# A change to a kernel

A Trainium2 kernel in raw Bass. Each change is traced through the code before it is run; then its result is given, and at the end why.

## The inputs

From the reference program:

~~~python
kernel_name = 'mk_conv_attn_hybrid_d4_conv_nchw512_r4_17d616'
~~~

The reference program's inputs, by name, type and shape:

~~~text
x: float32 [8, 128, 16, 16]
L0_conv_Wb: float32 [16, 128]
L0_conv_Wc: float32 [16, 128]
L0_conv_Wd: float32 [128, 128]
L0_conv_gamma: float32 [1]
L1_conv_W_qkv: float32 [384, 128]
L1_conv_b_qkv: float32 [384]
L1_conv_W_proj: float32 [128, 128]
L1_conv_b_proj: float32 [128]
L2_ffn_Wg: float32 [128, 8]
L2_ffn_W1: float32 [8, 128, 512]
L2_ffn_b1: float32 [8, 512]
L2_ffn_W2: float32 [8, 512, 128]
L2_ffn_b2: float32 [8, 128]
L3_attn_rope_cos: float32 [512, 16]
L3_attn_rope_sin: float32 [512, 16]
L3_attn_W_q: float32 [128, 128]
L3_attn_W_k: float32 [128, 128]
L3_attn_W_v: float32 [128, 128]
L3_attn_W_o: float32 [128, 128]
L3_attn_q_norm_w: float32 [16]
L3_attn_k_norm_w: float32 [16]
L3_ffn_router: float32 [128, 8]
L3_ffn_shared_gate: float32 [128, 64]
L3_ffn_shared_up: float32 [128, 64]
L3_ffn_shared_down: float32 [64, 128]
L3_ffn_W_gate: float32 [8, 128, 64]
L3_ffn_W_up: float32 [8, 128, 64]
L3_ffn_W_down: float32 [8, 64, 128]
~~~

## The kernel

This version passes the check below. Parts that the changes do not touch are left out, as marked.

~~~python
from contextlib import ExitStack
import concourse.bass as bass
from concourse import mybir
from concourse.alu_op_type import AluOpType as ALU
F32 = mybir.dt.float32
BF16 = mybir.dt.bfloat16
I32 = mybir.dt.int32
U32 = mybir.dt.uint32
ACT = mybir.ActivationFunctionType
AX = mybir.AxisListType
P = 128
IMAGES = 8
N = 256
TOKENS = IMAGES * N
GROUPS = 4
W = TOKENS // GROUPS
TILES = W // P
PAIR = W // N
NT = N // P
HEADS, HD = 8, 16
SLOTS = 4
EXPERTS = 8
# ... lines 23 to 28 left out
class Signal:
    def __init__(self, sem, per, ahead):
        self.sem, self.per, self.ahead = sem, per, per if ahead else 0
    def after(self, turn, count=None):
        return turn * self.per + self.ahead + (self.per if count is None else count)
    def before(self, turn):
        return turn * self.per + self.ahead
class Chain:
    def __init__(self, eng, sem, idle=None):
        self.eng, self.sem, self.idle, self.count, self.base = eng, sem, idle, 0, 0
    def turn(self, i, steps):
        self.base, self.count = i * steps, 0
    def __call__(self, ins):
        ins.then_inc(self.sem, 1)
        self.count += 1
        self.eng.wait_ge(self.sem, self.base + self.count)
        if self.idle is not None:
            self.eng.sem_inc(self.idle, 1)
    def ended(self, steps):
        assert self.count == steps, f"a turn has {self.count} linked steps, not {steps}"
def kernel_body(nc, A, out):
    with ExitStack() as ctx:
        def sb(name, shape, dt=F32):
            return ctx.enter_context(nc.sbuf_tensor(name, shape, dt))
        def sem(name):
            return ctx.enter_context(nc.semaphore(name))
        def signal(name, per, ahead=False):
            return Signal(sem(name), per, ahead)
        bank = [ctx.enter_context(nc.psum_tensor(f"bank{k}", [P, 512], F32)) for k in range(8)]
        R = sb("R", [P, TOKENS])
        XN_C = sb("XN_C", [P, TOKENS])
        XN_T = sb("XN_T", [P, TOKENS])
        R_C = sb("R_C", [P, TOKENS])
        ident = sb("ident", [P, P])
# ... lines 63 to 80 left out
        Wg = sb("Wg", [P, EXPERTS])
# ... lines 82 to 91 left out
        router = sb("router", [P, EXPERTS])
        Wgate = sb("Wgate", [P, EXPERTS, EH])
        Wup = sb("Wup", [P, EXPERTS, EH])
        Wdown = sb("Wdown", [P, 4, P])
        Sgate = sb("Sgate", [P, EH])
        Sup = sb("Sup", [P, EH])
        Sdown = sb("Sdown", [EH, P])
        rows_f = sb("rows_f", [3 * EXPERTS, EXPERTS, EH])
        iota_i = sb("iota_i", [P, EXPERTS], I32)
        iota8 = sb("iota8", [P, EXPERTS])
        expert_rows = sb("expert_rows", [3 * EXPERTS, EXPERTS * EH], BF16)
        xs = sb("xs", [P, W])
        v_s = sb("v_s", [P, TILES, P])
        xT_s = sb("xT_s", [P, W])
        E_s = sb("E_s", [P, SLOTS, NT, N])
        ET_s = sb("ET_s", [P, SLOTS, 2, N])
        negmax = sb("negmax", [P, PAIR, HEADS, NT])
        rowsum = sb("rowsum", [P, PAIR, HEADS, NT])
        rinv = sb("rinv", [P, PAIR, HEADS, NT])
        o_raw = sb("o_raw", [P, 2, N])
        rx = sb("rx", [P, NT, 2, P])
        shift = sb("shift", [P, TILES])
        oT = sb("oT", [P, 2, N])
        q_s = o_raw[0:16, :, :].rearrange("p f n -> p (f n)")
# ... lines 116 to 122 stand in the diff
        gm = sb("gm", [P, PAIR, 2])
# ... lines 124 to 131 stand in the diff
        OUT = out.rearrange("b c h w -> c b (h w)")
        def hold(eng):
            eng.sem_inc(idle, 1)
        def rsqrt(on, link, a, n, fused=True):
            y, v, t = rstd[:, a:a + n], var[:, a:a + n], ntmp[:, a:a + n]
            if fused:
                for k in range(RSQRT):
                    newton_step(on, link, k, y, v, t)
                return
            newton_step(on, link, 0, y, v, t)
            for _ in range(3):
                link(on.tensor_tensor(t, y, y, ALU.mult))
                link(on.tensor_tensor(t, t, v, ALU.mult))
                link(on.tensor_scalar(t, t, -0.5, 1.5, ALU.mult, ALU.add))
                link(on.tensor_tensor(y, t, y, ALU.mult))
        RSQRT, RSQRT_POOL = 10, 13
        def newton_step(on, link, k, y, v, t):
            if k == 0:
                link(on.tensor_scalar(y.bitcast(I32), v.bitcast(I32), -0.5, float(0x5F3759DF), ALU.mult, ALU.add))
            elif k % 3 == 1:
                link(on.tensor_tensor(t, y, y, ALU.mult))
            elif k % 3 == 2:
                link(on.scalar_tensor_tensor(t, t, -0.5, v, ALU.mult, ALU.mult))
            else:
                link(on.scalar_tensor_tensor(y, t, 1.5, y, ALU.add, ALU.mult))
        def norm_step(dve, link, k, eps, tiles, done):
            a, n = tiles[0], len(tiles)
# ... lines 159 to 171 left out
            else:
# ... lines 173 to 175 left out
                ins.then_inc(done.sem, 1)
        NORM = 3 + RSQRT
        w_raw, w_c, w_l2, w_l3, w_pads = (sem(n) for n in (
# ... lines 179 to 181 left out
        with nc.Block() as block:
            @block.sync
            def _(sp):
# ... lines 185 to 191 left out
                sp.dma_start(wraw[32:32 + EXPERTS, 6, :], A["L2_ffn_b2"]).then_inc(w_raw, 16)
                for kind in range(2):
                    sp.dma_start(wraw[64 + kind:65 + kind, 6, :], A["L1_conv_b_qkv"][None, kind * P:(kind + 1) * P]).then_inc(w_raw, 16)
                sp.dma_start(gamma_all[:, :], A["L0_conv_gamma"][None, :].broadcast_to([P, 1])).then_inc(w_c, 16)
                sp.dma_start(bv_all[:, :], A["L1_conv_b_qkv"][None, 2 * P:3 * P].broadcast_to([P, P])).then_inc(w_c, 16)
                sp.dma_start(bp_all[:, :], A["L1_conv_b_proj"][None, :].broadcast_to([P, P])).then_inc(w_c, 16)
# ... lines 198 to 200 left out
                sp.dma_start(norm_w[:, 0, :], A["L3_attn_q_norm_w"][None, :].broadcast_to([P, HD])).then_inc(w_l3, 16)
                sp.dma_start(norm_w[:, 1, :], A["L3_attn_k_norm_w"][None, :].broadcast_to([P, HD])).then_inc(w_l3, 16)
                sp.dma_start(Wg[:, :], A["L2_ffn_Wg"]).then_inc(w_l2, 16)
                sp.dma_start(W1[:, :, :], A["L2_ffn_W1"].rearrange("e d f -> d e f")).then_inc(w_l2, 16)
                sp.dma_start(W2[:, :, :], A["L2_ffn_W2"].rearrange("e (q f) c -> f (e q) c", f=P)).then_inc(w_l2, 16)
                for n, name in enumerate(("L3_attn_W_q", "L3_attn_W_k", "L3_attn_W_v")):
                    sp.dma_start(Wqkv3[:, n * P:(n + 1) * P], A[name]).then_inc(w_l2, 16)
                for h in range(HEADS):
                    sp.dma_start(Wo3[32 * (h % SLOTS):32 * (h % SLOTS) + HD, h // SLOTS, :],
                                 A["L3_attn_W_o"][h * HD:(h + 1) * HD, :]).then_inc(w_l2, 16)
# ... lines 211 to 218 left out
            def _(pool):
# ... lines 220 to 247 left out
            def _(pe):
                pe.wait_ge(s_ident, 1)
                pe.wait_ge(w_raw, 9 * 16)
                pe.wait_ge(s_zero, 2)
                for n in range(5):
                    nc.tensor.transpose(bank[n][:, 0:P], wraw[:, n, :], ident[:, :]).then_inc(s_wT, 1)
                nc.tensor.transpose(bank[6][:, 0:P], wraw[:, 6, :], ident[:, :]).then_inc(s_wT, 1)
                pe.wait_ge(s_wp, 1)
                nc.tensor.transpose(bank[6][:, P:2 * P], bias_rows[:, :], ident[:, :]).then_inc(s_wT, 1)
                for half in range(2):
                    nc.tensor.transpose(bank[5][:, half * P:(half + 1) * P], Wp_raw[:, half, :], ident[:, :]).then_inc(s_wT, 1)
            @block.vector
            def _(dve):
# ... lines 261 to 294 left out
        s_S, s_nm, s_E = signal("l0_scores", 2), signal("l0_negmax", 2), signal("l0_exp", 4)
        s_ET, s_ETs, s_O = signal("l0_ET", 2), signal("l0_ET_stored", 2), signal("l0_O", 2)
        s_r, s_rc, s_mm, s_gm, s_done = (signal("l0_r", 1), signal("l0_r_c", 1), signal("l0_moments", 1),
                                         signal("l0_group_moments", 1), signal("l0_done", 1, True))
        s_link = sem("l0_steps")
        with nc.Block() as block:
            @block.sync
            def _(sp):
                with sp.Fori(0, GROUPS) as i:
                    sp.wait_ge(ps_d.sem, ps_d.before(i))
                    sp.dma_start(xs[:, :].rearrange("p (b n) -> p b n", n=N), X[:, bass.ds(i * PAIR, PAIR), :]).then_inc(x_in.sem, 16)
            @block.tensor
            def _(pe):
# ... lines 308 to 352 left out
            def _(act):
                with act.Fori(0, GROUPS) as i:
# ... lines 355 to 363 left out
                    for b in range(PAIR):
                        act.wait_ge(s_nm.sem, s_nm.after(i, b + 1))
                        for t in range(NT):
                            nc.scalar.activation(E_s[:, b, t, 0:N], bank[4 + b][:, t * N:(t + 1) * N], ACT.Exp,
                                                 bias=negmax[:, b, 0, t:t + 1],
                                                 accum_out=rowsum[:, b, 0, t:t + 1]).then_inc(s_E.sem, 1)
            @block.vector
            def _(dve):
                link = Chain(dve, s_link)
                STEPS = 9 + RSQRT
# ... lines 374 to 442 left out
        xs_in = [signal(f"l1_xs_in{b}", 16) for b in range(2)]
# ... lines 444 to 449 left out
        with nc.Block() as block:
            @block.sync
            def _(sp):
# ... lines 453 to 471 left out
            def _(pe):
                pe.sem_inc(p_v.sem, p_v.ahead)
                with pe.Fori(0, GROUPS // 2) as i:
                    for b in range(2):
                        pe.wait_ge(xs_in[b].sem, xs_in[b].after(i))
                        pe.wait_ge(a_qk.sem, a_qk.after(i, b - 1))
                        for kind in range(2):
                            nc.tensor.matmul(bank[3 * b + kind][:, :], Wqk1[:, kind, :], xs2[:, b, :],
                                             start=True, stop=True).then_inc(p_q.sem, 1)
                        pe.wait_ge(v_st.sem, v_st.after(i, b - 1))
                        for t in range(TILES):
                            ins = nc.tensor.matmul(bank[3 * b + 2][:, t * P:(t + 1) * P], xs2[:, b, t * P:(t + 1) * P],
                                                   WvT[:, :], start=True, stop=True)
                        ins.then_inc(p_v.sem, 1)
            @block.scalar
            def _(act):
                act.sem_inc(a_qk.sem, a_qk.ahead)
                with act.Fori(0, GROUPS // 2) as i:
                    for b in range(2):
                        act.wait_ge(s_c3.sem, s_c3.after(i, b - 1))
                        for kind in range(2):
                            act.wait_ge(p_q.sem, p_q.after(i, 2 * b + kind + 1))
                            ins = nc.scalar.activation(qk_f[:, b, kind, :], bank[3 * b + kind][:, :], ACT.Identity,
                                                       bias=bqk[:, kind:kind + 1], scale=HD ** -0.5 if kind == 0 else 1.0)
# ... lines 496 to 503 left out
            def _(dve):
                dve.sem_inc(s_c3.sem, s_c3.ahead)
                dve.sem_inc(v_st.sem, v_st.ahead)
                with dve.Fori(0, GROUPS // 2) as i:
                    for b in range(2):
                        dve.wait_ge(p_v.sem, p_v.after(i, b + 1))
                        nc.vector.tensor_tensor(vall[:, bass.ds((i * 2 + b) * W, W)].rearrange("p (t c) -> p t c", c=P),
                                                bank[3 * b + 2][:, :].rearrange("p (t c) -> p t c", c=P),
                                                bv_all[:, None, :].broadcast_to([P, TILES, P]), ALU.add).then_inc(v_st.sem, 1)
                        dve.wait_ge(s_c1.sem, s_c1.after(i, b + 1))
                        nc.vector.tensor_tensor(qk_f[:, b, :, :], qk_f[:, b, :, :], parts[:, b, 0, :, :], ALU.subtract).then_inc(s_r1.sem, 1)
                    for b in range(2):
                        dve.wait_ge(s_c2.sem, s_c2.after(i, b + 1))
                        nc.vector.tensor_tensor(parts[:, b, 2, :, :], qk_f[:, b, :, :], parts[:, b, 1, :, :], ALU.subtract).then_inc(s_c3.sem, 1)
            @block.gpsimd
            def _(pool):
                nc.gpsimd.memset(v_pad[:, :, :, :, :], 0.0).then_inc(s_vpad, 1)
                pool.wait_ge(s_vpad, 1)
        prep1.close()
        UNITS = PAIR * HEADS
        ET_LAG, PV_LAG = 2, 3
        ON_ACT = 8
# ... lines 526 to 536 left out
        def attention(name, windowed, Wp, qk_in):
            s_v = signal(name + "_v_padded", PAIR)
            s_S, s_nm, s_E = signal(name + "_scores", UNITS, True), signal(name + "_negmax", UNITS), signal(name + "_exp", UNITS)
            s_ET, s_PV = signal(name + "_ET", UNITS), signal(name + "_PV", UNITS, True)
            s_ETs, s_ETa = signal(name + "_ET_stored", UNITS - UNITS // ON_ACT), signal(name + "_ET_stored_act", UNITS // ON_ACT)
            s_o, s_rx, s_rT, s_oT, s_y = (signal(name + "_o", PAIR), signal(name + "_rinv_spread", PAIR), signal(name + "_rinvT", PAIR),
                                          signal(name + "_oT", PAIR), signal(name + "_y", PAIR))
            s_ri, s_mv, s_rs = signal(name + "_rinv", PAIR), signal(name + "_moments", PAIR), signal(name + "_rstd", PAIR)
            s_xn, s_xT, s_kept, s_done = (signal(name + "_xn", PAIR), signal(name + "_xnT", PAIR), signal(name + "_xn_kept", PAIR, True),
                                          signal(name + "_done", PAIR))
            s_link, s_link_p = sem(name + "_steps"), sem(name + "_pool_steps")
# ... lines 548 to 552 left out
            with nc.Block() as block:
                @block.sync
                def _(sp):
                    read_stack(sp, bass.ds(1, 1), 1, qk_in[1])
                    with sp.Fori(1, GROUPS) as i:
                        for b in range(PAIR):
                            sp.wait_ge(s_S.sem, s_S.after(i, (b - 1) * HEADS))
                            read_stack(sp, bass.ds(i * PAIR + b, 1), b, qk_in[b])
                @block.tensor
                def _(pe):
# ... lines 563 to 620 left out
                    def steps(i, s, new):
# ... lines 622 to 654 left out
                def _(act):
                    def steps(i, s, new):
                        r, image = s % HEADS, s // HEADS - 1
                        if r == NORMALISE and exists(i, image - 1):
                            b = (image - 1) % PAIR
                            act.wait_ge(s_rs.sem, s_rs.after(i, image))
                            for t in range(b * NT, (b + 1) * NT):
                                ins = nc.scalar.activation(xn_s[:, t * P:(t + 1) * P], r_s[:, t * P:(t + 1) * P], ACT.Identity,
                                                           bias=shift[:, t:t + 1], scale=rstd[:, t:t + 1])
# ... lines 664 to 673 left out
                        if new:
# ... lines 675 to 677 left out
                            for t in range(NT):
# ... lines 679 to 683 left out
                                ins = nc.scalar.activation(to, of,
                                                           ACT.Exp, bias=negmax[:, s // HEADS, s % HEADS, t:t + 1],
                                                           accum_out=rowsum[:, s // HEADS, s % HEADS, t:t + 1])
# ... lines 687 to 696 left out
                def _(dve):
                    link = Chain(dve, s_link)
                    STEPS = 3
                    def steps(i, s, new):
# ... lines 701 to 723 left out
                        if r == ADD and exists(i, image - 1):
# ... lines 725 to 727 left out
                            dve.wait_ge(s_kept.sem, s_kept.after(i, image - 1))
# ... lines 729 to 738 left out
                            dve.sem_inc(s_mv.sem, 1)
# ... lines 740 to 742 left out
                def _(pool):
                    link = Chain(pool, s_link_p, idle)
                    def pad(i, b):
                        pool.wait_ge(s_PV.sem, s_PV.after(i, (b - 1) * HEADS))
                        hold(pool)
                        nc.gpsimd.tensor_copy(v_pad[:, b, :, :, 0:HD],
                                              vall[:, bass.ds(i * W + b * N, N)].rearrange("p (t h d) -> p t h d", t=NT, d=HD)).then_inc(s_v.sem, 1)
# ... lines 750 to 757 left out
                    def rsqrt_image(i, image):
# ... lines 759 to 765 left out
                        nc.gpsimd.tensor_scalar(shift[:, a:a + NT], shift[:, a:a + NT], -1.0, None, ALU.mult).then_inc(s_rs.sem, 1)
                        link.ended(RSQRT_POOL + 2)
                    def keep(i, image):
                        b = image % PAIR
                        pool.wait_ge(s_xn.sem, s_xn.after(i, image + 1))
# ... lines 771 to 773 left out
                        nc.gpsimd.tensor_copy(R[:, bass.ds(i * W + image * N, N)], r_s[:, b * N:(b + 1) * N]).then_inc(s_kept.sem, 1)
                    pool.sem_inc(s_kept.sem, s_kept.ahead)
                    def turn(i):
                        pad(i, 0)
                        if exists(i, -2):
                            rsqrt_image(i, -2)
                        if exists(i, -1):
                            spread(i, -1)
                        if exists(i, -2):
                            keep(i, -2)
                        pad(i, 1)
                        if exists(i, -1):
                            rsqrt_image(i, -1)
                        spread(i, 0)
                        if exists(i, -1):
                            keep(i, -1)
                    turn(0)
                    with pool.Fori(1, GROUPS) as i:
                        turn(i)
                    rsqrt_image(GROUPS, -2)
                    spread(GROUPS, -1)
                    keep(GROUPS, -2)
                    rsqrt_image(GROUPS, -1)
                    keep(GROUPS, -1)
        attention("l1", False, Wp1, qk_in)
        layer2 = ctx.enter_context(ExitStack())
        def sb2(name, shape, dt=F32):
            return layer2.enter_context(nc.sbuf_tensor(name, shape, dt))
        PB = sb2("PB", [P, GROUPS * 2 * W])
# ... lines 803 to 926 stand in the diff
        D_LAG, RING, RING_G = 3, 4, 2
        Y_STORE, Y_TURN, ADD_Y, NORM_Y = D_LAG, 5, 7, 8
        XN_TURN, XN_KEEP = NORM_Y + NORM + 2, NORM_Y + NORM + 4
        def ff_turns(eng, steps):
            for s in range(FT):
                steps(0, s, True)
            with eng.Fori(1, GROUPS) as i:
                for s in range(FT):
                    steps(i, s, True)
            for s in range(XN_KEEP + 1):
                steps(GROUPS, s, False)
        with nc.Block() as block:
            @block.tensor
            def _(pe):
                def steps(i, s, new):
                    if new:
                        if exists(i, s - 4):
                            pe.wait_ge(s_z.sem, s_z.after(i, s - 3))
                        nc.tensor.matmul(bank[s % 4][:, :], W1[:, s // 4, s % 4 * P:(s % 4 + 1) * P],
                                         XN_C[:, bass.ds(i * W, W)], start=True, stop=True).then_inc(s_U.sem, 1)
                    f = s - D_LAG
                    if exists(i, f) and (new or f < 0):
# ... lines 949 to 958 left out
                    if s == XN_TURN and exists(i, -1):
                        pe.wait_ge(s_xn.sem, s_xn.after(i, 0))
                        for t in range(TILES):
                            ins = nc.tensor.transpose(bank[5][:, t * P:(t + 1) * P], xn_s[:, t * P:(t + 1) * P], ident[:, :])
                        ins.then_inc(s_xT.sem, 1)
                pe.wait_ge(w_l2, 20 * 16)
                ff_turns(pe, steps)
            @block.vector
            def _(dve):
                link = Chain(dve, s_link)
                STEPS = 2 + NORM
                def steps(i, s, new):
                    if new:
# ... lines 972 to 974 left out
                        nc.vector.tensor_tensor(z_s[:, s % RING, :].rearrange("p (w n) -> p w n", w=2),
                                                bank[s % 4][:, None, :].broadcast_to([P, 2, W]),
                                                PB[:, bass.ds(i * 2 * W, 2 * W)].rearrange("p (w n) -> p w n", w=2),
                                                ALU.mult).then_inc(s_z.sem, 1)
# ... lines 979 to 988 left out
            def _(act):
                def steps(i, s, new):
                    if s == Y_STORE and exists(i, -1):
                        act.wait_ge(s_D.sem, s_D.after(i, 0))
                        nc.scalar.activation(y_s[:, :], bank[7][:, :], ACT.Identity, bias=b2two[:, :]).then_inc(s_ys.sem, 1)
                    if new:
                        act.wait_ge(s_z.sem, s_z.after(i, s + 1))
                        if exists(i, s - RING_G):
                            act.wait_ge(s_h.sem, s_h.after(i, s - RING_G + 1))
                        nc.scalar.activation(g_s[:, s % RING_G, :], z_s[:, s % RING, :], ACT.Gelu,
                                             bias=b1[:, s:s + 1]).then_inc(s_g.sem, 1)
                    if s == XN_KEEP and exists(i, -1):
                        act.wait_ge(s_xT.sem, s_xT.after(i, 0))
                        hold(act)
                        nc.scalar.copy(XN_C[:, bass.ds(i * W - W, W)], bank[5][:, :])
                ff_turns(act, steps)
            @block.gpsimd
            def _(pool):
                def steps(i, s, new):
                    if new:
                        pool.wait_ge(s_g.sem, s_g.after(i, s + 1))
                        if exists(i, s - RING):
                            pool.wait_ge(s_D.sem, s_D.after(i, s - RING + 1))
                        nc.gpsimd.tensor_tensor(h_s[:, s % RING, :], g_s[:, s % RING_G, 0:W], g_s[:, s % RING_G, W:2 * W],
                                                ALU.add).then_inc(s_h.sem, 1)
                ff_turns(pool, steps)
# ... lines 1015 to 1025 left out
        xs_in = [signal(f"l3_xs_in{b}", 16) for b in range(2)]
# ... lines 1027 to 1033 left out
        s_link = sem("l3_prep_steps")
        with nc.Block() as block:
            @block.sync
            def _(sp):
# ... lines 1038 to 1056 left out
            def _(pe):
# ... lines 1058 to 1074 left out
            def _(act):
                act.sem_inc(s_st.sem, s_st.ahead)
                with act.Fori(0, GROUPS // 2) as i:
                    for b in range(2):
                        act.wait_ge(s_qp.sem, s_qp.after(i, b - 1))
                        for t in range(TILES):
                            act.wait_ge(s_proj.sem, s_proj.after(i, b * TILES + t + 1))
# ... lines 1082 to 1085 left out
                            nc.scalar.copy(vall[:, bass.ds((i * 2 + b) * W + t * P, P)], bank[t][:, 2 * P:3 * P]).then_inc(s_st.sem, 1)
                        act.wait_ge(s_qks.sem, s_qks.after(i, b + 1))
                        nc.scalar.activation(qa[:, b, :, :], qk3[:, b, :, :], ACT.Square).then_inc(s_sq.sem, 1)
                    for b in range(2):
                        act.wait_ge(s_out[b].sem, s_out[b].before(i))
# ... lines 1091 to 1094 left out
                    for b in range(2):
                        act.wait_ge(s_r1.sem, s_r1.after(i, b + 1))
                        nc.scalar.copy(parts3[:, b, 1, :, :], rest3[:, b, :, :]).then_inc(s_c2.sem, 1)
            @block.vector
            def _(dve):
                link = Chain(dve, s_link)
                STEPS = 3 + RSQRT
                for ahead in (s_qp, s_r1, s_c3):
                    dve.sem_inc(ahead.sem, ahead.ahead)
                with dve.Fori(0, GROUPS // 2) as i:
                    for b in range(2):
# ... lines 1106 to 1112 left out
                        nc.vector.tensor_tensor(flat, flat, rstd[:, 0:heads, None].broadcast_to([P, heads, HD]), ALU.mult).then_inc(s_rms.sem, 1)
# ... lines 1114 to 1121 left out
                        nc.vector.tensor_tensor(qp[:, b, :, :, :].rearrange("p t c (d h) -> p (t c) h d", h=HEADS),
                                                qa[:, b, :, :].rearrange("p t (c h d) -> p (t c) h d", c=2, d=HD),
                                                qb[:, b, :, :].rearrange("p t (c h d) -> p (t c) h d", c=2, d=HD), ALU.add).then_inc(s_qp.sem, 1)
                        link.ended(STEPS)
                    for b in range(2):
                        dve.wait_ge(s_c3.sem, s_c3.after(i, b - 1))
                        dve.wait_ge(s_c1.sem, s_c1.after(i, b + 1))
                        for kind in range(2):
                            ins = nc.vector.tensor_tensor(rest3[:, b, kind, :], bank[4 + 2 * b + kind][:, :], parts3[:, b, 0, kind, :], ALU.subtract)
                        ins.then_inc(s_r1.sem, 1)
                    for b in range(2):
                        dve.wait_ge(s_c2.sem, s_c2.after(i, b + 1))
                        nc.vector.tensor_tensor(parts3[:, b, 2, :, :], rest3[:, b, :, :], parts3[:, b, 1, :, :], ALU.subtract).then_inc(s_c3.sem, 1)
            @block.gpsimd
            def _(pool):
                H = HD // 2
                with pool.Fori(0, GROUPS // 2) as i:
                    for b in range(2):
                        pool.wait_ge(s_rms.sem, s_rms.after(i, b + 1))
                        for t in range(TILES):
                            x = qk3[:, b, t, :].rearrange("p (c h d) -> p c h d", c=2, d=HD)
                            y = qb[:, b, t, :].rearrange("p (c h d) -> p c h d", c=2, d=HD)
                            s = sinw[:, t % NT, :, None, :].broadcast_to([P, 2, HEADS, HD])
                            nc.gpsimd.tensor_tensor(y[:, :, :, 0:H], x[:, :, :, H:HD], s[:, :, :, 0:H], ALU.mult)
                            ins = nc.gpsimd.tensor_tensor(y[:, :, :, H:HD], x[:, :, :, 0:H], s[:, :, :, H:HD], ALU.mult)
# ... lines 1147 to 1156 stand in the diff
        wT = sb("wT", [PARTS * EXPERTS, TOKENS], BF16)
        s_lg, s_sh, s_pe, s_wp, s_wT, s_rT, s_rc = (sem("l3_" + n) for n in (
            "logits", "shifted", "router_exp", "weight_parts", "weightsT", "residualT", "residual_c"))
        s_link = sem("router_steps")
        with nc.Block() as block:
            @block.tensor
            def _(pe):
                for t in range(ALL):
                    ins = nc.tensor.matmul(bank[4][:, t * EXPERTS:(t + 1) * EXPERTS], XN_C[:, t * P:(t + 1) * P],
                                           router[:, :], start=True, stop=True)
                ins.then_inc(s_lg, 1)
                for t in range(ALL):
                    nc.tensor.transpose(bank[t // TILES][:, t % TILES * P:(t % TILES + 1) * P], R[:, t * P:(t + 1) * P],
                                        ident[:, :]).then_inc(s_rT, 1)
                pe.wait_ge(s_rc, GROUPS)
                pe.wait_ge(s_wp, 1)
                for t in range(ALL):
                    nc.tensor.matmul(bank[t // TILES][0:PARTS * EXPERTS, t % TILES * P:(t % TILES + 1) * P],
                                     w_parts[:, t, :, :], identb[:, :], start=True, stop=True).then_inc(s_wT, 1)
            @block.scalar
            def _(act):
                act.wait_ge(s_sh, 1)
                nc.scalar.activation(pr[:, 1, :, :], pr[:, 0, :, :], ACT.Exp).then_inc(s_pe, 1)
                for g in range(GROUPS):
                    act.wait_ge(s_rT, (g + 1) * TILES)
                    nc.scalar.copy(R_C[:, g * W:(g + 1) * W], bank[g][:, :]).then_inc(s_rc, 1)
                for g in range(GROUPS):
                    act.wait_ge(s_wT, (g + 1) * TILES)
                    nc.scalar.copy(wT[:, g * W:(g + 1) * W], bank[g][0:PARTS * EXPERTS, :])
            @block.vector
            def _(dve):
                link = Chain(dve, s_link)
                wide = [P, ALL, EXPERTS]
                dve.wait_ge(s_lg, 1)
                logits = bank[4][:, 0:ALL * EXPERTS].rearrange("p (t e) -> p t e", e=EXPERTS)
                link(nc.vector.tensor_reduce(best[:, 0, :], logits, AX.X, ALU.max))
                nc.vector.tensor_tensor(pr[:, 0, :, :], logits, best[:, 0, :, None].broadcast_to(wide), ALU.subtract).then_inc(s_sh, 1)
# ... lines 1194 to 1219 left out
        with nc.Block() as block:
            @block.tensor
            def _(pe):
                with pe.Fori(0, GROUPS) as i:
                    pe.wait_ge(s_sum.sem, s_sum.before(i))
                    for s in range(BLOCKS + 1):
                        if s < BLOCKS:
# ... lines 1227 to 1231 left out
                            for to, w, done in ((bank[s % 2], Wgate[:, 2 * s:2 * s + 2, :] if s < 4 else Sgate[:, :], s_G),
                                                (bank[2 + s % 2], Wup[:, 2 * s:2 * s + 2, :] if s < 4 else Sup[:, :], s_Up)):
                                nc.tensor.matmul(to[0:m, :], w, XN_C[:, bass.ds(i * W, W)], start=True, stop=True).then_inc(done.sem, 1)
# ... lines 1235 to 1247 left out
            def _(act):
                with act.Fori(0, GROUPS) as i:
                    for n in range(BLOCKS):
                        m = P if n < 4 else EH
                        act.wait_ge(s_G.sem, s_G.after(i, n + 1))
                        if n >= 2:
                            act.wait_ge(s_m.sem, s_m.after(i, n - 1))
                        nc.scalar.activation(a_s[0:m, n % 2, :], bank[n % 2][0:m, :], ACT.Silu).then_inc(s_si.sem, 1)
            @block.vector
            def _(dve):
# ... lines 1258 to 1278 left out
            def _(sp):
                sp.sem_inc(s_out.sem, s_out.ahead)
                with sp.Fori(0, GROUPS) as i:
                    sp.wait_ge(s_sum.sem, s_sum.after(i))
                    sp.dma_start(OUT[:, bass.ds(i * PAIR, PAIR), :], y_s[:, :].rearrange("p (b n) -> p b n", n=N)).then_inc(s_out.sem, 16)
                sp.wait_ge(s_out.sem, 16 * (GROUPS + 1))
# ... lines 1285 to 1304 left out
~~~

## The check

Each version is built for the chip and then run in the instruction-level simulator with its race detector on. The run must end, and the outputs must be finite and agree with the reference within bounds. A version can fail by a data race, a semaphore race, a deadlock, NaN or inf, wrong values, a read of memory that it has not written, or a refusal by the build. The simulator fills memory that was never written with NaN and refuses most reads of bytes that still belong to an earlier tile.

## Change 1, to the kernel above

~~~diff
--- before.py
+++ after.py
@@ -116,7 +116,6 @@
         k_s = oT[0:16, :, :].rearrange("p f n -> p (f n)")
         r_s = sb("r_s", [P, W])
         xn_s = sb("xn_s", [P, W])
-        xc_s = sb("xc_s", [P, W])
         stats = sb("stats", [P, TILES, 6])
         mv = sb("mv", [P, TILES, 2])
         mm_s = sb("mm_s", [P, PAIR, 2])
@@ -124,8 +123,8 @@
         var = sb("var", [P, 64])
         rstd = sb("rstd", [P, 64])
         ntmp = sb("ntmp", [P, 64])
-        top = sb("top", [P, TILES, 8])
-        gate = sb("gate", [P, 6, TILES])
+        top2 = sb("top2", [P, TOKENS // P, 8])
+        gate = sb("gate", [P, 5, TOKENS // P])
         y_s = sb("y_s", [P, W])
         idle = sem("idle")
         X = A["x"].rearrange("b c h w -> c b (h w)")
@@ -803,124 +802,193 @@
         z_s = sb2("z_s", [P, 4, 2 * W])
         g_s = sb2("g_s", [P, 2, 2 * W])
         h_s = sb2("h_s", [P, 4, W])
-        xs_in = signal("l2_xs_in", 16)
-        s_S, s_nm, s_E = signal("l2_scores", 2, True), signal("l2_negmax", 2), signal("l2_exp", 2)
-        s_ET, s_ETs, s_O = signal("l2_ET", 2), signal("l2_ET_stored", 2), signal("l2_O", 2)
-        s_xn, s_xT, s_xTs, s_xc = signal("l2_xn", 1), signal("l2_xnT", 1), signal("l2_xnT_stored", 1), signal("l2_xn_c", 1, True)
-        s_lg, s_gap, s_e, s_p = signal("l2_logits", 1), signal("l2_gap", 1), signal("l2_gate_exp", 1), signal("l2_gates", 1)
-        s_pb, s_done = signal("l2_gate_rows", 2), signal("l2_done", 2, True)
+        def is_image(i, n):
+            return not isinstance(i, int) or i * PAIR + n >= 0
+        def image_turns(eng, steps):
+            for i in range(2):
+                for s in range(PAIR):
+                    steps(i, s, True)
+            with eng.Fori(2, GROUPS) as i:
+                for s in range(PAIR):
+                    steps(i, s, True)
+            for s in range(3):
+                steps(GROUPS, s, False)
+        xs_in = [signal(f"l2_xs_in{b}", 16) for b in range(PAIR)]
+        s_S, s_nm, s_E = signal("l2_scores", PAIR, True), signal("l2_negmax", PAIR), signal("l2_exp", PAIR)
+        s_ET, s_ETs, s_O = signal("l2_ET", PAIR), signal("l2_ET_stored", PAIR), signal("l2_O", PAIR)
+        s_r, s_rs, s_xn, s_xT, s_kept, s_done = (signal("l2_" + n, PAIR) for n in ("r", "rstd", "xn", "xnT", "r_kept", "done"))
         s_link = sem("l2_steps")
         with nc.Block() as block:
             @block.sync
             def _(sp):
                 with sp.Fori(0, GROUPS) as i:
-                    sp.wait_ge(s_S.sem, s_S.before(i))
-                    sp.dma_start(xs[:, :], XN_C[:, bass.ds(i * W, W)]).then_inc(xs_in.sem, 16)
+                    for b in range(PAIR):
+                        sp.wait_ge(s_S.sem, s_S.after(i, b - 1))
+                        sp.dma_start(xs[:, b * N:(b + 1) * N], XN_C[:, bass.ds(i * W + b * N, N)]).then_inc(xs_in[b].sem, 16)
             @block.tensor
             def _(pe):
-                pe.sem_inc(s_S.sem, s_S.ahead)
-                with pe.Fori(0, GROUPS) as i:
-                    pe.wait_ge(xs_in.sem, xs_in.after(i))
-                    pe.wait_ge(s_done.sem, s_done.before(i))
-                    for b in range(PAIR):
+                def steps(i, s, new):
+                    if new:
+                        pe.wait_ge(xs_in[s].sem, xs_in[s].after(i))
+                        if is_image(i, s - 2):
+                            pe.wait_ge(s_E.sem, s_E.after(i, s - 1))
                         for t in range(NT):
-                            a = b * N + t * P
-                            ins = nc.tensor.matmul(bank[b][:, t * N:(t + 1) * N], xs[:, a:a + P], xs[:, b * N:(b + 1) * N],
+                            a = s * N + t * P
+                            ins = nc.tensor.matmul(bank[s][:, t * N:(t + 1) * N], xs[:, a:a + P], xs[:, s * N:(s + 1) * N],
                                                    start=True, stop=True)
                         ins.then_inc(s_S.sem, 1)
-                    for b in range(PAIR):
-                        pe.wait_ge(s_E.sem, s_E.after(i, b + 1))
+                    n = s - 1
+                    b = n % PAIR
+                    if is_image(i, n) and (new or n < 0):
+                        pe.wait_ge(s_E.sem, s_E.after(i, n + 1))
+                        if is_image(i, n - 2):
+                            pe.wait_ge(s_ETs.sem, s_ETs.after(i, n - 1))
                         for t in range(NT):
                             for kt in range(NT):
                                 ins = nc.tensor.transpose(bank[2 + b][:, kt * N + t * P:kt * N + (t + 1) * P],
                                                           E_s[:, b, t, kt * P:(kt + 1) * P], ident[:, :])
                         ins.then_inc(s_ET.sem, 1)
-                    for b in range(PAIR):
-                        pe.wait_ge(s_ETs.sem, s_ETs.after(i, b + 1))
+                    if is_image(i, s - 3) and (new or s < 3):
+                        n = s - 3
+                        pe.wait_ge(s_xn.sem, s_xn.after(i, n + 1))
+                        if is_image(i, n - 2):
+                            pe.wait_ge(s_done.sem, s_done.after(i, n - 1))
+                        for t in range(NT):
+                            a = n % PAIR * N + t * P
+                            ins = nc.tensor.transpose(bank[6 + n % PAIR][:, t * P:(t + 1) * P], xn_s[:, a:a + P], ident[:, :])
+                        ins.then_inc(s_xT.sem, 1)
+                    n = s - 1
+                    if is_image(i, n) and (new or n < 0):
+                        if is_image(i, n - 2):
+                            pe.wait_ge(s_r.sem, s_r.after(i, n - 1))
+                        pe.wait_ge(s_ETs.sem, s_ETs.after(i, n + 1))
                         for t in range(NT):
                             for kt in range(NT):
                                 ins = nc.tensor.matmul(bank[4 + b][:, t * P:(t + 1) * P], ET_s[:, b, kt, t * P:(t + 1) * P],
-                                                       XN_T[:, bass.ds(i * W + (b * NT + kt) * P, P)],
+                                                       XN_T[:, bass.ds(i * W + n * N + kt * P, P)],
                                                        start=(kt == 0), stop=(kt == NT - 1))
                         ins.then_inc(s_O.sem, 1)
-                    pe.wait_ge(s_xn.sem, s_xn.after(i))
-                    for t in range(TILES):
-                        ins = nc.tensor.transpose(bank[6][:, t * P:(t + 1) * P], xn_s[:, t * P:(t + 1) * P], ident[:, :])
-                    ins.then_inc(s_xT.sem, 1)
-                    pe.wait_ge(s_xTs.sem, s_xTs.after(i))
-                    for t in range(TILES):
-                        ins = nc.tensor.matmul(bank[7][:, t * EXPERTS:(t + 1) * EXPERTS], xc_s[:, t * P:(t + 1) * P], Wg[:, :],
-                                               start=True, stop=True)
-                    ins.then_inc(s_lg.sem, 1)
-                    pe.wait_ge(s_p.sem, s_p.after(i))
-                    for w in range(2):
-                        for t in range(TILES):
-                            ins = nc.tensor.transpose(bank[w][:, t * P:(t + 1) * P],
-                                                      gate[:, 3 + w, t:t + 1].broadcast_to([P, P]), ident[:, :])
-                        ins.then_inc(s_pb.sem, 1)
+                pe.sem_inc(s_S.sem, s_S.ahead)
+                image_turns(pe, steps)
             @block.scalar
             def _(act):
-                act.sem_inc(s_done.sem, s_done.ahead)
-                with act.Fori(0, GROUPS) as i:
-                    for b in range(PAIR):
-                        act.wait_ge(s_nm.sem, s_nm.after(i, b + 1))
+                def steps(i, s, new):
+                    if new:
+                        act.wait_ge(s_nm.sem, s_nm.after(i, s + 1))
+                        if is_image(i, s - 2):
+                            act.wait_ge(s_ET.sem, s_ET.after(i, s - 1))
                         for t in range(NT):
-                            ins = nc.scalar.activation(E_s[:, b, t, :], bank[b][:, t * N:(t + 1) * N], ACT.Exp,
-                                                       bias=negmax[:, b, 0, t:t + 1], accum_out=rowsum[:, b, 0, t:t + 1])
+                            ins = nc.scalar.activation(E_s[:, s, t, :], bank[s][:, t * N:(t + 1) * N], ACT.Exp,
+                                                       bias=negmax[:, s, 0, t:t + 1], accum_out=rowsum[:, s, 0, t:t + 1])
                         ins.then_inc(s_E.sem, 1)
-                    act.wait_ge(s_xc.sem, s_xc.before(i))
-                    act.wait_ge(s_xT.sem, s_xT.after(i))
-                    nc.scalar.copy(xc_s[:, :], bank[6][:, :]).then_inc(s_xTs.sem, 1)
-                    act.wait_ge(s_gap.sem, s_gap.after(i))
-                    nc.scalar.activation(gate[:, 1, :], gate[:, 0, :], ACT.Exp).then_inc(s_e.sem, 1)
-                    for w in range(2):
-                        act.wait_ge(s_pb.sem, s_pb.after(i, w + 1))
+                    n = s - 3
+                    if is_image(i, n) and (new or n < 0):
+                        act.wait_ge(s_xT.sem, s_xT.after(i, n + 1))
                         hold(act)
-                        nc.scalar.copy(PB[:, bass.ds(i * 2 * W + w * W, W)], bank[w][:, :]).then_inc(s_done.sem, 1)
+                        nc.scalar.copy(XN_C[:, bass.ds(i * W + n * N, N)], bank[6 + n % PAIR][:, 0:N]).then_inc(s_done.sem, 1)
+                    n = s - 2
+                    if is_image(i, n) and (new or n < 0):
+                        if is_image(i, n - 2):
+                            act.wait_ge(s_xT.sem, s_xT.after(i, n - 1))
+                        act.wait_ge(s_rs.sem, s_rs.after(i, n + 1))
+                        for t in range(n % PAIR * NT, (n % PAIR + 1) * NT):
+                            ins = nc.scalar.activation(xn_s[:, t * P:(t + 1) * P], r_s[:, t * P:(t + 1) * P], ACT.Identity,
+                                                       bias=shift[:, t:t + 1], scale=rstd[:, t:t + 1])
+                        ins.then_inc(s_xn.sem, 1)
+                image_turns(act, steps)
             @block.vector
             def _(dve):
                 link = Chain(dve, s_link)
-                STEPS = 3 + NORM + 3
-                with dve.Fori(0, GROUPS) as i:
-                    link.turn(i, STEPS)
-                    for b in range(PAIR):
-                        dve.wait_ge(s_S.sem, s_S.after(i, b + 1))
-                        nc.vector.tensor_reduce(negmax[:, b, 0, :], bank[b][:, :].rearrange("p (t k) -> p t k", t=NT),
-                                                AX.X, ALU.max, negate=True).then_inc(s_nm.sem, 1)
-                    for b in range(PAIR):
-                        dve.wait_ge(s_ET.sem, s_ET.after(i, b + 1))
-                        nc.vector.tensor_copy(ET_s[:, b, :, :].rearrange("p k n -> p (k n)"), bank[2 + b][:, :]).then_inc(s_ETs.sem, 1)
-                    link(nc.vector.reciprocal(rinv[:, :, 0, :], rowsum[:, :, 0, :]))
-                    dve.wait_ge(s_O.sem, s_O.after(i))
-                    for b in range(PAIR):
+                def steps(i, s, new):
+                    n = s - 2
+                    old = is_image(i, n) and (new or n < 0)
+                    tiles = range(n % PAIR * NT, (n % PAIR + 1) * NT)
+                    if old:
+                        link.turn(i * PAIR + n, NORM)
+                        dve.wait_ge(s_O.sem, s_O.after(i, n + 1))
+                        if is_image(i, n - 2):
+                            dve.wait_ge(s_kept.sem, s_kept.after(i, n - 1))
+                            dve.wait_ge(s_xn.sem, s_xn.after(i, n - 1))
                         for t in range(NT):
-                            a = b * N + t * P
-                            ins = nc.vector.scalar_tensor_tensor(r_s[:, a:a + P], bank[4 + b][:, t * P:(t + 1) * P],
+                            a = n * N + t * P
+                            b = n % PAIR
+                            ins = nc.vector.scalar_tensor_tensor(r_s[:, b * N + t * P:b * N + (t + 1) * P],
+                                                                 bank[4 + b][:, t * P:(t + 1) * P],
                                                                  rinv[:, b, 0, t:t + 1], R[:, bass.ds(i * W + a, P)],
                                                                  ALU.mult, ALU.add)
-                    link(ins)
-                    hold(dve)
-                    link(nc.vector.tensor_copy(R[:, bass.ds(i * W, W)], r_s[:, :]))
-                    for k in range(NORM + 1):
-                        norm_step(dve, link, k, 1e-5, range(TILES), s_xn)
-                    dve.wait_ge(s_lg.sem, s_lg.after(i))
-                    hold(dve)
-                    for t in range(TILES):
-                        ins = nc.vector.max(top[:, t, :], bank[7][:, t * EXPERTS:(t + 1) * EXPERTS])
-                    link(ins)
-                    nc.vector.tensor_tensor(gate[:, 0, :], top[:, :, 1], top[:, :, 0], ALU.subtract).then_inc(s_gap.sem, 1)
-                    dve.wait_ge(s_e.sem, s_e.after(i))
-                    link(nc.vector.tensor_scalar(gate[:, 2, :], gate[:, 1, :], 1.0, None, ALU.add))
-                    link(nc.vector.reciprocal(gate[:, 3, :], gate[:, 2, :]))
-                    nc.vector.tensor_tensor(gate[:, 4, :], gate[:, 1, :], gate[:, 3, :], ALU.mult).then_inc(s_p.sem, 1)
-                    link.ended(STEPS)
+                        ins.then_inc(s_r.sem, 1)
+                        dve.wait_ge(s_r.sem, s_r.after(i, n + 1))
+                        norm_step(dve, link, 0, 1e-5, tiles, s_xn)
+                    if new:
+                        dve.wait_ge(s_S.sem, s_S.after(i, s + 1))
+                        nc.vector.tensor_reduce(negmax[:, s, 0, :], bank[s][:, :].rearrange("p (t k) -> p t k", t=NT),
+                                                AX.X, ALU.max, negate=True).then_inc(s_nm.sem, 1)
+                    if old:
+                        for k in range(1, 6):
+                            norm_step(dve, link, k, 1e-5, tiles, s_xn)
+                    if is_image(i, s - 1) and (new or s < 1):
+                        b = (s - 1) % PAIR
+                        dve.wait_ge(s_ET.sem, s_ET.after(i, s))
+                        if is_image(i, s - 3):
+                            dve.wait_ge(s_O.sem, s_O.after(i, s - 2))
+                        nc.vector.reciprocal(rinv[:, b, 0, :], rowsum[:, b, 0, :])
+                        nc.vector.tensor_copy(ET_s[:, b, :, :].rearrange("p k n -> p (k n)"), bank[2 + b][:, :]).then_inc(s_ETs.sem, 1)
+                    if old:
+                        for k in range(6, NORM):
+                            norm_step(dve, link, k, 1e-5, tiles, s_xn)
+                        a = tiles[0]
+                        nc.vector.scalar_tensor_tensor(shift[:, a:a + NT], mv[:, a:a + NT, 0], -1.0, rstd[:, a:a + NT],
+                                                       ALU.mult, ALU.mult).then_inc(s_rs.sem, 1)
+                        link.ended(NORM)
+                image_turns(dve, steps)
             @block.gpsimd
             def _(pool):
-                pool.sem_inc(s_xc.sem, s_xc.ahead)
                 with pool.Fori(0, GROUPS) as i:
-                    pool.wait_ge(s_xTs.sem, s_xTs.after(i))
-                    hold(pool)
-                    nc.gpsimd.tensor_copy(XN_C[:, bass.ds(i * W, W)], xc_s[:, :]).then_inc(s_xc.sem, 1)
+                    for b in range(PAIR):
+                        pool.wait_ge(s_r.sem, s_r.after(i, b + 1))
+                        hold(pool)
+                        nc.gpsimd.tensor_copy(R[:, bass.ds(i * W + b * N, N)], r_s[:, b * N:(b + 1) * N]).then_inc(s_kept.sem, 1)
+        ALL = TOKENS // P
+        s_lg, s_gap, s_e, s_p, s_pb, s_pbs = (sem("l2_" + n) for n in (
+            "logits", "gap", "gap_exp", "gates", "gate_rows", "gate_rows_kept"))
+        s_link = sem("l2_gate_steps")
+        with nc.Block() as block:
+            @block.tensor
+            def _(pe):
+                pe.wait_ge(w_l2, 20 * 16)
+                for t in range(ALL):
+                    ins = nc.tensor.matmul(bank[7][:, t * EXPERTS:(t + 1) * EXPERTS], XN_C[:, t * P:(t + 1) * P], Wg[:, :],
+                                           start=True, stop=True)
+                ins.then_inc(s_lg, 1)
+                pe.wait_ge(s_p, 1)
+                for g in range(GROUPS):
+                    for w in range(2):
+                        k = 2 * g + w
+                        if k >= 4:
+                            pe.wait_ge(s_pbs, k - 3)
+                        for t in range(TILES):
+                            ins = nc.tensor.transpose(bank[k % 4][:, t * P:(t + 1) * P],
+                                                      gate[:, 3 + w, g * TILES + t:g * TILES + t + 1].broadcast_to([P, P]), ident[:, :])
+                        ins.then_inc(s_pb, 1)
+            @block.scalar
+            def _(act):
+                act.wait_ge(s_gap, 1)
+                nc.scalar.activation(gate[:, 1, :], gate[:, 0, :], ACT.Exp).then_inc(s_e, 1)
+                for k in range(2 * GROUPS):
+                    act.wait_ge(s_pb, k + 1)
+                    nc.scalar.copy(PB[:, k * W:(k + 1) * W], bank[k % 4][:, :]).then_inc(s_pbs, 1)
+            @block.vector
+            def _(dve):
+                link = Chain(dve, s_link)
+                dve.wait_ge(s_lg, 1)
+                for t in range(ALL):
+                    ins = nc.vector.max(top2[:, t, :], bank[7][:, t * EXPERTS:(t + 1) * EXPERTS])
+                link(ins)
+                nc.vector.tensor_tensor(gate[:, 0, :], top2[:, :, 1], top2[:, :, 0], ALU.subtract).then_inc(s_gap, 1)
+                dve.wait_ge(s_e, 1)
+                link(nc.vector.tensor_scalar(gate[:, 2, :], gate[:, 1, :], 1.0, None, ALU.add))
+                link(nc.vector.reciprocal(gate[:, 3, :], gate[:, 2, :]))
+                nc.vector.tensor_tensor(gate[:, 4, :], gate[:, 1, :], gate[:, 3, :], ALU.mult).then_inc(s_p, 1)
         s_U, s_z, s_g, s_h, s_D = (signal(n, FT) for n in ("ff_up", "ff_gated", "ff_gelu", "ff_hidden", "ff_down"))
         s_ys, s_yT, s_xn, s_xT = (signal("ff_y_stored", 1), signal("ff_yT", 1), signal("ff_xn", 1), signal("ff_xnT", 1))
         s_link = sem("ff_steps")
@@ -1147,10 +1215,8 @@
                         ins.then_inc(s_rot.sem, 1)
         prep3.close()
         attention("l3", True, Wo3, qk_in3)
-        ALL = TOKENS // P
         pr = sb("pr", [P, 4, ALL, EXPERTS])
         best = sb("best", [P, 3, ALL])
-        top2 = sb("top2", [P, ALL, 8])
         top2i = sb("top2i", [P, ALL, 8], U32)
         top2f = sb("top2f", [P, ALL, 8])
         w_parts = sb("w_parts", [P, ALL, PARTS, EXPERTS], BF16)
~~~

### Trace

1. Hunks in order.
- `xc_s` is removed.
- `top` [P,4,8] becomes `top2` [P,16,8], and `gate` becomes [P,5,16].
- The layer 2 attention block is rebuilt as an image pipeline (`is_image`, `image_turns`). It uses per-image `xs_in[b]`, banks 0/1 for scores, 2/3 for E transposes, 4/5 for O and 6/7 for xn transposes. Semaphores are `s_S, s_nm, s_E, s_ET, s_ETs, s_O, s_r, s_rs, s_xn, s_xT, s_kept, s_done`.
- ScalarE now forms `xn_s` and writes `XN_C`. Pool writes `R`.
- A second block computes all gates at once: bank 7, then banks 0-3, then `PB`.
- The later `ALL` and `top2` definitions go.

2. Constants: W=512, PAIR=2, TILES=4, NT=2, ALL=16, NORM=13. Space per partition: -2048 (`xc_s`), -128 (`top`), `gate` from 96 to 320 bytes, `top2` 512 bytes moved earlier. Peaks before the old `top2` place change by -2048-128+224+512 = -1440 bytes. It shrinks.

3. Which images are handled? Let m = 2i+n. `image_turns` runs i=0,1 in Python, 2,3 in `Fori`, then i=4 with s=0,1,2 and `new` False. For i=0, s=0 all lagged parts have m<0 and are skipped. At i=1, s=0: n=-1 is image 1, n=-2 image 0, n=-3 is -1 and skipped. In the loop the smallest m is 4-3=1, and the smallest reuse test, n-2 with n=-3, is at m=-1. Is that a bad wait? `s_done.after(2, -4)` = 0, which is met at once and needs nothing, since image 1 has no predecessor in bank 7. Tail: s=0 gives ET/O of image 7, r of 6, xT of 5; s=1 gives r and xn of 7, xT of 6; s=2 gives xT and `XN_C` of 7. Each image occurs once.

4. Input DMA. `s_S.after(i, b - 1)` = 2i+b+1, with `s_S` starting at 2 through `pe.sem_inc(s_S.sem, s_S.ahead)`. Images 0 and 1 pass with thresholds 1 and 2; image 2 needs 3, which is scores of image 0 complete, so that xs half is free. Could two DMAs share `xs_in[0]` in flight? No: image 2's load waits for image 0's scores, and those waited for `xs_in[0]` ≥ 16. The full 16 is the completion count that the Trainium skill's DMA page requires.

5. PSUM reuse.
- Scores m into bank m%2: `s_E.after(i, s - 1)` = m-1 finished exps, so exp m-2 is done, and that exp waited for the negmax read.
- Banks 2/3: `s_ETs.after(i, n - 1)` covers image m-2's copy.
- Banks 4/5: `s_r.after(i, n - 1)` covers the DVE read of m-2.
- Banks 6/7: `s_done.after(i, n - 1)` covers ScalarE's copy of m-2.

No two engines share a bank. In the PE step the xT part changes `n` but not `b`; `n = s - 1` is restored before the O matmuls and `b` still equals (s-1)%2, so `bank[4 + b]` is right.

6. SBUF buffers with two slots.
- `E_s`: `s_ET.after(i, s - 1)` covers PE's read of m-2.
- `ET_s`: at step s image s-1 waits `s_O.after(i, s - 2)`, so O of image s-3 is done.
- `r_s`: waits for both `s_kept` and `s_xn` of m-2; DVE's own statistics reads were chained earlier.
- `xn_s`: ScalarE waits `s_xT.after(i, n - 1)`.
- `rstd`, `shift`: rewritten only after the `s_xn` wait of m-2.

7. `rinv` is written by a reciprocal with no increment. Is it read too early? The Trainium skill's VectorE page says DRAIN does not make same-engine read-after-write safe. Here the `ET_s` copy behind it increments `s_ETs`, PE waits it before O, and DVE waits `s_O.after(i, n + 1)` before using `rinv`. VectorE is FIFO and the next op starts after the pipe empties, so the later copy's completion covers the reciprocal. Overwriting: `rinv` of image m is read in step m+2 and rewritten in step m+3, after DVE has waited its own `s_r.after(i, n + 1)`, whose increment is on the last of those reads.

8. `rowsum`, `negmax` reuse. Exp m writes `rowsum[m%2]`; the reciprocal of m-2 reads it in DVE step m-1, before negmax m, and exp m waits `s_nm`. Closed. `negmax` m is written after `s_S` m, which follows `s_E` m-2. Also closed.

9. Norm chain. `link.turn(i * PAIR + n, NORM)` gives base 13m. Steps are k=0, 1..5, 6..12: 13 in all. Old `STEPS = 3 + NORM + 3` had six other links and ran k through NORM, so k=NORM carried `done` and k<13 carry one link each. The chained total agrees with `link.ended(NORM)`. `s_xn` therefore gets no increment from DVE, only ScalarE's one per image. The body of the first branches is left out. `shift` = mv·(-1)·rstd runs after the last link, and `s_rs` is on it; rstd·r+shift equals (r-mean)·rstd. Its operands are [P,2] on all partitions in SBUF, which is legal.

10. Statistics read `r_s`: DVE waits its own `s_r.after(i, n + 1)` before k=0. `R` of image m is read before `s_r` m; Pool writes those columns only after it.

11. Does the pipeline lock? In step s, PE does S(s); ET(s-1) on E(s-1); xT(s-3) on xn(s-3); O(s-1) on ETs(s-1). DVE does r(s-2) on O(s-2) from PE step s-1, nm(s), then ETs(s-1) on ET(s-1), which PE issues before O(s-1). xn(s-3) sits at the end of ScalarE step s-1 and needs rs(s-3) from DVE step s-1, which needs ET(s-2) from PE step s-1. ScalarE's done(s-3) needs xT(s-3), issued before O(s-1). Every edge goes back, so there is no cycle, and the tail drops entries only.

12. `XN_C` image m is overwritten by ScalarE after xT(m), long after its DMA landed (PE waited `xs_in`). `XN_T` is only read. The removed Pool copy leaves no other writer.

13. Gate block. PE waits `w_l2` at 320, the threshold that the ff block also uses, then 16 matmuls fill bank 7 columns 0-127. `s_lg` is on the last and PE matmuls complete in order. 16 max ops are linked before the subtraction. `gate` rows 0-4 are all within 5. PE waits `s_p`; for k=4 it waits `s_pbs` ≥ 1, so copy 0 has freed bank 0; for k=7, ≥ 4. `PB[:, k * W]` with k=2g+w equals the old i*2W+w*W. ScalarE waits k+1 on `s_pb`, each increment being on the last transpose of its four. The missing `hold` only omits a `sem_inc` of `idle`, and no printed line waits on that.

14. Names and semaphores: 18 become 15+7=22 for this layer. `ALL` and `top2` exist before the router uses them. Uses of `xc_s`, `top` or `gate` row 5 in omitted lines cannot be seen. The boundary between blocks carries `XN_C` and `R` to the gates and ff, as it carries `XN_C` into this layer.

15. No fault was found. The riskiest new access is `r_s` rewriting for image m while Pool and ScalarE still use m-2; the two waits on `s_kept` and `s_xn` close it. The unlinked `rinv` comes next, closed through `s_ETs` and `s_O`. The forecast is a pass.

Verdict before the run: it passes the check (chance of passing: 88 in 100).

### Result

The version passed the check.

## Why change 1 passed

A near version failed with a data race:

~~~text
RaceCondition: Single-core race (core 0)
READ(rinv) without proper synchronization with prior op WRITE(rinv) which is DVE instruction #349, but this READ is only synchronized with DVE instructions through #348.
Prior Instruction I-2570 : DVE Reciprocal out=[dt.float32@rinv_set:[[32, 128], [1, 2]]] in=[dt.float32@rowsum_set:[[32, 128], [1, 2]]] 
[cut]
~~~

From that version to this one:

~~~diff
--- before.py
+++ after.py
@@ -932,6 +932,6 @@
                         if is_image(i, s - 3):
                             dve.wait_ge(s_O.sem, s_O.after(i, s - 2))
+                        nc.vector.reciprocal(rinv[:, b, 0, :], rowsum[:, b, 0, :])
                         nc.vector.tensor_copy(ET_s[:, b, :, :].rearrange("p k n -> p (k n)"), bank[2 + b][:, :]).then_inc(s_ETs.sem, 1)
-                        nc.vector.reciprocal(rinv[:, b, 0, :], rowsum[:, b, 0, :])
                     if old:
                         for k in range(6, NORM):
~~~

The easiest place to break is `rinv`. The line `nc.vector.reciprocal(rinv[:, b, 0, :], rowsum[:, b, 0, :])` has no increment, and the next step uses `rinv[:, b, 0, t:t + 1]` as a pointer scalar. In this version the reciprocal precedes the `tensor_copy` into `ET_s`, which increments `s_ETs`. PE waits for that before the O matmuls, and DVE waits for `s_O` before reading.

The near version places the reciprocal after the copy. `s_ETs` then vouches only for earlier DVE work: the message has the write as #349 and the read synchronized through #348, likely the copy. The pair is likely image 0. Its reciprocal runs at i=0, s=1, where `old` is false and no norm links follow. For image 1 and later, the chained steps `range(6, NORM)` come after the reciprocal and would cover it.

The message gives the checker's rule: a read must be synchronized up to the writing instruction. The Trainium skill's VectorE page adds that DRAIN makes no same-engine read-after-write safe, a `[P,1]` scalar operand included. Whether the near version reads stale data on a chip is not run.

The `r_s` rewrite is kept right by the waits on `s_kept` and `s_xn` for the image two back.

The trace in hindsight. Step 7 decided it and names the protection that the near version lacks, though step 15 ranks the `r_s` rewrite above it. Step 7 is false in "the next op starts after the pipe empties": the skill's VectorE page says a next op that is not held starts earlier. The cover is the later DVE increment, as the message counts it. Step 5 is false in "No two engines share a bank": PE writes banks 0 and 1, and DVE and ScalarE both read them, kept apart by `s_S`, `s_nm` and `s_E`. The other counts hold on recount: -1440 bytes, 13 links, 22 semaphores. Step 9 left the body of `norm_step` unseen and step 14 left later uses of `xc_s`; the pass settles both for the checker.

To carry over. When a pipeline rewrite leaves a write without its own increment, check that the increment its reader relies on sits on a compute instruction or a drain of the same engine after that write, or comes behind such a drain or a wait on such an increment, and check the first trips, where later chained steps that would cover it are skipped.
